# Widening the sorted token rows to 192 floats and housing the expert stage's mix and norm tiles in the rope table

A Trainium2 kernel in raw Bass, reviewed for correctness before it was run.

## The reference

~~~python
import numpy as np
import jax
import jax.numpy as jnp
def _softmax(x, axis=-1):
    return jax.nn.softmax(x, axis=axis)
def _gelu(x):
    return jax.nn.gelu(x, approximate=True)
def _silu(x):
    return jax.nn.silu(x)
def _sigmoid(x):
    return jax.nn.sigmoid(x)
def _layernorm(x, axis=-1, eps=1e-05):
    m = jnp.mean(x, axis=axis, keepdims=True)
    v = jnp.var(x, axis=axis, keepdims=True)
    return (x - m) / jnp.sqrt(v + eps)
def _scatter_add(tgt, idx, src, axis=0):
    return tgt.at[idx].add(src)
def _segment_sum(src, seg, n):
    return jax.ops.segment_sum(src, seg, n)
kernel_name = 'mk_seq_postln_d1_jaxref_r8_557d6e'
def setup_inputs(seed: int=0):
    np.random.seed(seed)
    _w = jnp.asarray
    def _L0_attn_setup():
        import math
        import jax, jax.numpy as jnp
        import numpy as np
        E = 128
        H = 16
        KVH = 8
        N_REP = H // KVH
        HD = E // H // 2
        DEPTH = 12
        LAMBDA_INIT = 0.8 - 0.6 * math.exp(-0.3 * DEPTH)
        EPS = 1e-06
        ROPE_BASE = 10000.0
        def rope_tables(T):
            inv_freq = 1.0 / ROPE_BASE ** (np.arange(0, HD, 2, dtype=np.float32) / HD)
            t = np.arange(T, dtype=np.float32)
            freqs = np.outer(t, inv_freq)
            return (jnp.asarray(np.cos(freqs)), jnp.asarray(np.sin(freqs)))
        def apply_rope(x, cos, sin):
            d = x.shape[-1] // 2
            c = cos[None, :, None, :]
            s = sin[None, :, None, :]
            x1, x2 = (x[..., :d], x[..., d:])
            return jnp.concatenate([x1 * c + x2 * s, -x1 * s + x2 * c], axis=-1)
        def causal_attn(q, k, v, scale):
            T = q.shape[1]
            mask = jnp.tril(jnp.ones((T, T), dtype=bool))
            s = jnp.einsum('bthd,bshd->bhts', q, k) * scale
            s = jnp.where(mask[None, None], s, jnp.finfo(s.dtype).min)
            p = jax.nn.softmax(s, axis=-1)
            return jnp.einsum('bhts,bshd->bthd', p, v)
        key = jax.random.key(seed)
        ks = jax.random.split(key, 10)
        s = 0.02
        return {'x': jax.random.normal(ks[0], (4, 128, E), jnp.float32), 'Wq': jax.random.normal(ks[1], (E, E), jnp.float32) * s, 'Wk': jax.random.normal(ks[2], (E, E // N_REP), jnp.float32) * s, 'Wv': jax.random.normal(ks[3], (E, E // N_REP), jnp.float32) * s, 'Wo': jax.random.normal(ks[4], (E, E), jnp.float32) * s, 'lambda_q1': jax.random.normal(ks[5], (HD,), jnp.float32) * 0.1, 'lambda_k1': jax.random.normal(ks[6], (HD,), jnp.float32) * 0.1, 'lambda_q2': jax.random.normal(ks[7], (HD,), jnp.float32) * 0.1, 'lambda_k2': jax.random.normal(ks[8], (HD,), jnp.float32) * 0.1, 'rms_w': jnp.ones((2 * HD,), jnp.float32)}
    _L0_attn_in = _L0_attn_setup()
    def _L0_ffn_setup():
        import jax, jax.numpy as jnp
        import numpy as np
        B, S, DIM, FFN, E = (4, 256, 128, 512, 8)
        key = jax.random.key(seed)
        k0, k1, k2, k3 = jax.random.split(key, 4)
        scale = 0.02
        return {'hidden_states': jax.random.normal(k0, (B, S, DIM), jnp.float32), 'router_w': jax.random.normal(k1, (DIM, E), jnp.float32) * scale, 'router_b': jnp.zeros((E,), jnp.float32), 'w1': jax.random.normal(k2, (E, DIM, 2 * FFN), jnp.float32) * scale, 'w2': jax.random.normal(k3, (E, FFN, DIM), jnp.float32) * scale}
    _L0_ffn_in = _L0_ffn_setup()
    _d = {'L0_attn_x': _L0_attn_in['x'], 'L0_attn_Wq': _L0_attn_in['Wq'], 'L0_attn_Wk': _L0_attn_in['Wk'], 'L0_attn_Wv': _L0_attn_in['Wv'], 'L0_attn_Wo': _L0_attn_in['Wo'], 'L0_attn_lambda_q1': _L0_attn_in['lambda_q1'], 'L0_attn_lambda_k1': _L0_attn_in['lambda_k1'], 'L0_attn_lambda_q2': _L0_attn_in['lambda_q2'], 'L0_attn_lambda_k2': _L0_attn_in['lambda_k2'], 'L0_attn_rms_w': _L0_attn_in['rms_w'], 'L0_ffn_router_w': _L0_ffn_in['router_w'], 'L0_ffn_router_b': _L0_ffn_in['router_b'], 'L0_ffn_w1': _L0_ffn_in['w1'], 'L0_ffn_w2': _L0_ffn_in['w2']}
    _x0 = _d['L0_attn_x']
    _d['L0_attn_x'] = jax.random.normal(jax.random.fold_in(jax.random.key(seed), 1), (8, 512, 128), dtype=_x0.dtype)
    del _x0
    return _d
def reference(L0_attn_x, L0_attn_Wq, L0_attn_Wk, L0_attn_Wv, L0_attn_Wo, L0_attn_lambda_q1, L0_attn_lambda_k1, L0_attn_lambda_q2, L0_attn_lambda_k2, L0_attn_rms_w, L0_ffn_router_w, L0_ffn_router_b, L0_ffn_w1, L0_ffn_w2):
    def _L0_attn_ref(x, Wq, Wk, Wv, Wo, lambda_q1, lambda_k1, lambda_q2, lambda_k2, rms_w):
        import math
        import jax, jax.numpy as jnp
        import numpy as np
        E = 128
        H = 16
        KVH = 8
        N_REP = H // KVH
        HD = E // H // 2
        DEPTH = 12
        LAMBDA_INIT = 0.8 - 0.6 * math.exp(-0.3 * DEPTH)
        EPS = 1e-06
        ROPE_BASE = 10000.0
        def rope_tables(T):
            inv_freq = 1.0 / ROPE_BASE ** (np.arange(0, HD, 2, dtype=np.float32) / HD)
            t = np.arange(T, dtype=np.float32)
            freqs = np.outer(t, inv_freq)
            return (jnp.asarray(np.cos(freqs)), jnp.asarray(np.sin(freqs)))
        def apply_rope(x, cos, sin):
            d = x.shape[-1] // 2
            c = cos[None, :, None, :]
            s = sin[None, :, None, :]
            x1, x2 = (x[..., :d], x[..., d:])
            return jnp.concatenate([x1 * c + x2 * s, -x1 * s + x2 * c], axis=-1)
        def causal_attn(q, k, v, scale):
            T = q.shape[1]
            mask = jnp.tril(jnp.ones((T, T), dtype=bool))
            s = jnp.einsum('bthd,bshd->bhts', q, k) * scale
            s = jnp.where(mask[None, None], s, jnp.finfo(s.dtype).min)
            p = jax.nn.softmax(s, axis=-1)
            return jnp.einsum('bhts,bshd->bthd', p, v)
        B, T, _ = x.shape
        q = (x @ Wq).reshape(B, T, 2 * H, HD)
        k = (x @ Wk).reshape(B, T, 2 * KVH, HD)
        v = (x @ Wv).reshape(B, T, KVH, 2, HD)
        cos, sin = rope_tables(T)
        q = apply_rope(q, cos, sin)
        k = apply_rope(k, cos, sin)
        q = q.reshape(B, T, H, 2, HD)
        k = k.reshape(B, T, KVH, 2, HD)
        q1, q2 = (q[:, :, :, 0], q[:, :, :, 1])
        k1, k2 = (k[:, :, :, 0], k[:, :, :, 1])
        vcat = v.reshape(B, T, KVH, 2 * HD)
        k1 = jnp.repeat(k1, N_REP, axis=2)
        k2 = jnp.repeat(k2, N_REP, axis=2)
        vcat = jnp.repeat(vcat, N_REP, axis=2)
        scale = HD ** (-0.5)
        attn1 = causal_attn(q1, k1, vcat, scale)
        attn2 = causal_attn(q2, k2, vcat, scale)
        lambda_1 = jnp.exp(jnp.sum(lambda_q1 * lambda_k1))
        lambda_2 = jnp.exp(jnp.sum(lambda_q2 * lambda_k2))
        lambda_full = lambda_1 - lambda_2 + LAMBDA_INIT
        attn = attn1 - lambda_full * attn2
        rms = jnp.sqrt(jnp.mean(attn * attn, axis=-1, keepdims=True) + EPS)
        attn = attn / rms * rms_w
        attn = attn * (1.0 - LAMBDA_INIT)
        attn = attn.reshape(B, T, H * 2 * HD)
        return attn @ Wo
    def _L0_ffn_ref(hidden_states, router_w, router_b, w1, w2):
        import jax, jax.numpy as jnp
        import numpy as np
        B, S, DIM, FFN, E = (4, 256, 128, 512, 8)
        b, s, d = hidden_states.shape
        x = hidden_states.reshape(-1, d)
        logits = x @ router_w + router_b
        route = jax.nn.softmax(logits, axis=1)
        max_prob = jnp.max(route, axis=1, keepdims=True)
        max_ind = jnp.argmax(route, axis=1)
        out = jnp.zeros_like(x)
        num_experts = w1.shape[0]
        for e in range(num_experts):
            h = x @ w1[e]
            a, g = jnp.split(h, 2, axis=1)
            y = jax.nn.silu(a) * g @ w2[e]
            out = jnp.where((max_ind == e)[:, None], y, out)
        out = out * max_prob
        return out.reshape(b, s, d)
    x = L0_attn_x
    x = _layernorm(x + _L0_attn_ref(x, L0_attn_Wq, L0_attn_Wk, L0_attn_Wv, L0_attn_Wo, L0_attn_lambda_q1, L0_attn_lambda_k1, L0_attn_lambda_q2, L0_attn_lambda_k2, L0_attn_rms_w), axis=-1)
    x = _layernorm(x + _L0_ffn_ref(x, L0_ffn_router_w, L0_ffn_router_b, L0_ffn_w1, L0_ffn_w2), axis=-1)
    return x
_drawn_inputs = setup_inputs
def setup_inputs(seed=0):
    import zlib
    import numpy as np
    out = dict(_drawn_inputs(seed))
    spreads = {'L0_attn_rms_w': (1.0, 0.6), 'L0_ffn_router_b': (0.0, 0.8)}
    factors = {'L0_attn_Wq': 3.682,
     'L0_attn_Wk': 3.663,
     'L0_attn_lambda_q1': 8.0,
     'L0_attn_lambda_k1': 8.0,
     'L0_attn_lambda_q2': 8.0,
     'L0_attn_lambda_k2': 8.0,
     'L0_ffn_router_w': 8.0,
     'L0_ffn_w1': 8.0,
     'L0_ffn_w2': 8.0}
    for name, (base, spread) in spreads.items():
        noise = np.random.default_rng([zlib.crc32(name.encode()), seed]).standard_normal(out[name].shape)
        drawn = base * np.exp(spread * noise) if base else spread * noise
        out[name] = jnp.asarray(drawn.astype(out[name].dtype))
    for name, factor in factors.items():
        out[name] = (out[name] * factor).astype(out[name].dtype)
    return out
~~~

## The kernel before

This version passed the check below.

Parts that the change does not touch are left out, as marked.

~~~python
import math
from contextlib import ExitStack
import numpy as np
import concourse.bass as bass
from concourse import mybir
F32 = mybir.dt.float32
BF16 = mybir.dt.bfloat16
U32 = mybir.dt.uint32
I32 = mybir.dt.int32
ALU = mybir.AluOpType
ACT = mybir.ActivationFunctionType
AX = mybir.AxisListType
B, T, E = 8, 512, 128
P = 128
H, KVH = 16, 8
HD = E // H // 2
NI = T // P
NX = 8
FFN = 512
NF = FFN // P
LAMBDA_INIT = 0.8 - 0.6 * math.exp(-0.3 * 12)
RMS_EPS, LN_EPS = 1e-6, 1e-5
MASKED = -1e30
BIG = 3e38
MINUS_ONES = float(np.uint32(0xBF80BF80).view(np.float32))
Q_PART = [0, 0, 0, 1, 1, 2]
K_PART = [0, 1, 2, 0, 1, 0]
TERMS = len(Q_PART)
L = 64
NB = T // L
KROWS = TERMS * HD
MAXROWS = 3
VW = 2 * HD + 1
SUPER = KVH // 2
NS = B * SUPER
CH = [0, 8, 1, 7, 2, 6, 3, 5, 4]
NC = len(CH)
NU = 2 * NC
LAG = 2
PHASES = NS + LAG
STEPS = [(0, 1), (2, 3), (3, 2), (4, 5), (5, 4), (6, 7), (7, 6), (8, 8)]
PIECES = [(0, 0, 256), (0, 256, T), (2, 448, T), (1, 64, 288), (1, 288, T), (4, 384, T), (3, 128, T), (5, 192, T),
          (6, 320, T), (7, 256, T)]
PV_AT = {3: [0], 5: [1, 2], 6: [3], 7: [4, 5], 8: [6]}
PV_TAIL_AT = {0: [7], 1: [8, 9]}
NPV = len(PIECES)
NEWTON = 15
SLOT = 256
NSLOT = B * T // SLOT + NX - 1
NTILE = B * T // P
PAD = T + SLOT
REGION = B * T + PAD
GROUP_BATCH = [B - 3, B - 2, B - 1]
FULL = [-((NX * (SLOT - 1) - T * (b + 1)) // SLOT) for b in GROUP_BATCH[:2]]
COUNT = [FULL[0], FULL[1] - FULL[0], NSLOT - FULL[1]]
FIRST = [0, FULL[0], FULL[1]]
BLOCKS = B * T // P + NX - 1 - 2 * FULL[1]
SHORT = 2 * COUNT[2] - BLOCKS
PAIRS = COUNT[2] - SHORT
ORDER = list(range(COUNT[2]))
COLUMN = list(range(FIRST[2])) + [FIRST[2] + i for i in ORDER]
WIDE = [2] * FIRST[2] + [2 if i < PAIRS else 1 for i in ORDER]
def before(j, steps):
    return sum(steps(i) for i in range(j))
def ln_before(j):
    return before(j, lambda i: 2 + 3 * WIDE[i])
def norm_before(j):
    return before(j, lambda i: WIDE[i])
def roots_before(j):
    return before(j, lambda i: 1 + WIDE[i])
def outs_before(j, par):
    return before(j, lambda i: 16 * WIDE[i] if i % 2 == par else 0)
SORTED_ROWS = NX * REGION + PAD
RING = 4
XW = E + 2
PAIR_USES = [(2, "turn_max", 1), (4, "turn_ot", 3)]
BATCH_USES = [(6, "q", -4), (8, "q2", -4), (2, "k", -3), (6, "k2", -3), (2, "v", -2)]
FOR_DVE = ("wo", "router", "rank")
CHAIN = {"turn_attn": (8, 8), "wo": (9, 8), "norm": (10, 3), "turn_x1": (10, 8), "router": (11, 2),
         "chances": (11, 6), "rank": (12, 2), "sort": (12, 6)}
CHAIN_SHORT = {"turn_attn": (8, 2), "wo": (8, 4), "norm": (8, 5), "turn_x1": (9, 1), "router": (9, 3),
               "chances": (9, 4), "rank": (9, 6), "sort": (9, 7)}
CHAIN_USES = ["turn_attn", "wo", "turn_x1", "router", "rank"]
TAIL = [("turn_ot", NS - 1)] + [(name, B - 1) for name in CHAIN_USES]
TAIL_NO = {use: n for n, use in enumerate(TAIL)}
JOBS = {"weigh": (6, 10, 3), "guess": (7, 4, 5), "stats": (9, 17, 6), "choose": (11, 9, 8), "chance": (12, 0, 2),
        "place": (12, 8, 3)}
JOBS_SHORT = {"stats": (8, 9), "choose": (9, 7), "chance": (9, 12), "place": (9, 13)}
def jobs_at(g, u):
    for b in range(B - 1):
        for name, (lag, first, steps) in JOBS.items():
            if b == B - 2 and name in JOBS_SHORT:
                lag, first = JOBS_SHORT[name]
                if (SUPER * b + lag, first) == (g, u):
                    for k in range(steps):
                        yield name, b, k
            else:
                k = (g - SUPER * b - lag) * NU + u - first
                if 0 <= k < steps:
                    yield name, b, k
def chain_at(name, g, t):
    for b in range(B - 1):
        lag, slot = (CHAIN_SHORT if b == B - 2 else CHAIN)[name]
        if (SUPER * b + lag, slot) == (g, t):
            return b
    return None
def uses(g, t):
    found = []
    for slot, name, lag in PAIR_USES:
        if slot == t and 0 <= g - lag < NS and (name, g - lag) not in TAIL_NO:
            found.append((name, g - lag))
    for slot, name, lag in BATCH_USES:
        b = (g - lag) // SUPER
        if slot == t and (g - lag) % SUPER == 0 and 1 <= b < B:
            found.append((name, b))
    for name in CHAIN_USES:
        b = chain_at(name, g, t)
        if b is not None:
            found.append((name, b))
    return found
def rings():
    nat, st, nat_out, st_out = {}, {}, 0, 0
    nat_at, st_at = [], []
    for g in range(PHASES):
        for t in range(NC):
            if g < NS:
                for u in (2 * t, 2 * t + 1):
                    nat["max", g, u] = len(nat_at)
                    nat_out += 1
                    nat_at.append(nat_out)
            if 0 <= g - LAG < NS:
                for u in (2 * t, 2 * t + 1):
                    st["exp", g - LAG, u] = len(st_at)
                    st_out += 1
                    st_at.append(st_out)
            for name, n in uses(g, t):
# ... lines 137 to 145 left out
NAT_NO, ST_NO, NAT_OUT, ST_OUT = rings()
NAT_RING, ST_RING = 3, 4
def build(nc, xT, x, wq, wv, wo, lam, rms, router_w, router_b, w12, c_rope, c_sign, c_ident, c_mask, c_tri, c_iota,
          c_rows, c_pad, out):
    with ExitStack() as ctx:
        def sb(name, shape, dt=F32):
            return ctx.enter_context(nc.sbuf_tensor(name, shape, dt))
        def bank(name, width=512):
            return ctx.enter_context(nc.psum_tensor(name, [P, width], F32))
        def sem(name):
            return ctx.enter_context(nc.semaphore(name))
        qk_parts = nc.dram_tensor("qk_parts", (B, 2, 2, SUPER * 2, TERMS, HD // 2, 4, T), BF16).ap()
        max_rows = nc.dram_tensor("max_rows", (NS, 2, 3, 2, 2, NB, L), BF16).ap()
        x_sorted = nc.dram_tensor("x_sorted", (SORTED_ROWS, XW), F32).ap()
        rope = sb("rope", [P, 4, T])
        ident = sb("ident", [P, P])
        bits = sb("bits", [P, 6, P], BF16)
# ... lines 163 to 215 left out
        x1t = sb("x1t", [P, T])
        x1_all = sb("x1_all", [P, NTILE, XW])
        BT = [P, NI, NX]
        logit = sb("logit", BT)
        less = sb("less", BT)
        chance = sb("chance", BT)
        coded = sb("coded", BT)
        chosen = sb("chosen", [P, 2, NI, NX], BF16)
        place_f = sb("place_f", BT)
        rmax = sb("rmax", [P, NI])
        rtop = sb("rtop", [P, NI])
        rsum = sb("rsum", [P, NI])
        pos_f = sb("pos_f", [P, NI])
        pos_u = sb("pos_u", [P, NTILE], U32)
        cnt4 = sb("cnt4", [P, NX])
        cnt = sb("cnt", [P, B + 1, NX], BF16)
        NG = max(COUNT)
        total = sb("total", [P, 3, NX])
        above = sb("above", [P, NX, 16])
        full = sb("full", [P, NX])
        upto = sb("upto", [P, NX, NX])
        cum = sb("cum", [P, NX])
        skip = sb("skip", [P, NX])
        moved = sb("moved", [P, NX])
        left = sb("left", [P, NX])
        used = sb("used", [P, 2, NX])
        row0 = sb("row0", [P, NX + 1])
        drow = sb("drow", [P, NX])
        last = sb("last", [P, NX + 1])
        dlast = sb("dlast", [P, NX])
        past = sb("past", [P, NG, NX])
        pm = sb("pm", [P, NG, NX])
        sums = sb("sums", [P, NG])
        sums2 = sb("sums2", [P, NG])
        es_f = sb("es_f", [P, NG])
        es_r = sb("es_r", [P, NG])
        base_f = sb("base_f", [P, NG])
        NL = COUNT[2]
        above2 = sb("above2", [P, 2, NX, 16])
        blocks = sb("blocks", [P, 2, NX])
        per2 = sb("per2", [P, 2, NX])
        upto2 = sb("upto2", [P, 2, NX, NX])
        cum2 = sb("cum2", [P, 2, NX])
        past2 = sb("past2", [P, 2, NL, NX])
        pm2 = sb("pm2", [P, 2, NL, NX])
        row02 = sb("row02", [P, 2, NX + 1])
        drow2 = sb("drow2", [P, 2, NX])
        base2 = sb("base2", [P, 2, NL])
        valid = sb("valid", [P, COUNT[2], SLOT // P], U32)
        es_i = sb("es_i", [P, NSLOT], I32)
        base_i = sb("base_i", [P, NSLOT], I32)
        pad_f = sb("pad_f", [P, NX])
        pad_i = sb("pad_i", [P, NX], I32)
        row_u = sb("row_u", [P, NSLOT, SLOT // P], U32)
        XS = RING * SLOT // P * XW
        wbuf = sb("wbuf", [P, RING, 3 * FFN])
        xr_flat = xr[:, :, :].rearrange("p i t -> p (i t)")
        xs = xr_flat[:, 0:XS].rearrange("p (n a d) -> p n a d", n=RING, a=SLOT // P)
        xst = xr_flat[:, XS:XS + 2 * SLOT].rearrange("p (n t) -> p n t", n=2)
        sa = sb("sa", [P, NF, SLOT])
        u_s = sb("u_s", [P, 2, NF, SLOT])
        ymix, ynorm = (sb(name, [P, 2, SLOT // P, E]) for name in ("ymix", "ynorm"))
        bst2 = sb("bst2", [P, SLOT // P, 6])
        bag2 = sb("bag2", [P, 2, SLOT // P, 2])
        var2 = sb("var2", [P, 2, SLOT // P])
        rstd2 = sb("rstd2", [P, 2, SLOT // P])
        shift2 = sb("shift2", [P, 2, SLOT // P])
        banks = [bank(f"bank{i}") for i in range(8)]
        nat_b, st_b, pv_b = banks[0:3], banks[3:7], banks[7]
        s_wq = sem("s_wq")
        s_wv = sem("s_wv")
        s_bits = sem("s_bits")
        s_sign = sem("s_sign")
        s_rope = sem("s_rope")
        s_const = sem("s_const")
        s_kminus = sem("s_kminus")
        s_xt = sem("s_xt")
        s_xn = sem("s_xn")
        s_half = sem("s_half")
        s_mzero = sem("s_mzero")
        s_vzero = sem("s_vzero")
        s_lam = sem("s_lam")
        s_lexp = sem("s_lexp")
        s_won = sem("s_won")
        s_first = sem("s_first")
        s_xr = sem("s_xr")
        s_split = [sem("s_split_q"), sem("s_split_k")]
        s_written = [sem("s_written_q"), sem("s_written_k")]
        s_vaug = sem("s_vaug")
        s_qd = [sem(f"s_qd{i}") for i in range(SUPER)]
        s_kd = [sem(f"s_kd{i}") for i in range(SUPER)]
        s_nat = sem("s_nat")
        s_nfree = sem("s_nfree")
        s_mt = sem("s_mt")
        s_msp = sem("s_msp")
        s_mw = sem("s_mw")
        s_mrow = [sem(f"s_mrow{i}") for i in range(SUPER)]
        s_st = sem("s_st")
        s_sfree = sem("s_sfree")
        s_pv = sem("s_pv")
        s_ot = sem("s_ot")
        s_rl = sem("s_rl")
        s_post = sem("s_post")
        s_rstd = sem("s_rstd")
        s_ss = sem("s_ss")
        s_newton = sem("s_newton")
        s_bn = sem("s_bn")
        s_x1 = sem("s_x1")
        s_tail = sem("s_tail")
        s_tfree = sem("s_tfree")
        s_zero = sem("s_zero")
        s_rt = sem("s_rt")
        s_rexp = sem("s_rexp")
        s_total = sem("s_total")
        s_pos = sem("s_pos")
        s_group = sem("s_group")
        s_es = sem("s_es")
        s_base = sem("s_base")
        s_valid = sem("s_valid")
        s_pad = sem("s_pad")
        s_spare = sem("s_spare")
        s_padded = sem("s_padded")
        s_scat = [sem(f"s_scat{i}") for i in range(3)]
# ... lines 339 to 351 left out
        RT_STEPS = 12
# ... lines 353 to 391 left out
        ALL_CONST = 16 * len(consts)
        TERMS_OF = [sorted(enumerate(parts_of), key=lambda of: of[1]) for parts_of in (Q_PART, K_PART)]
        PART_DONE = [1, 3, 4]
        HALF = [slice(0, T // 2), slice(T // 2, T)]
# ... lines 396 to 408 left out
        STORED = 16 * TERMS
        LOADED = 16 * 2
        MAXED = 16 * 2
# ... lines 412 to 493 left out
        def _(pe):
# ... lines 495 to 591 left out
            def use(name, n):
# ... lines 593 to 619 left out
                elif name == "turn_x1":
                    wait(pe, s_x1, 4 * n + 4)
                    for i in range(NI):
                        m = pe.transpose(bk[:, i * P:(i + 1) * P], x1_all[:, NI * n + i, 0:E], ident[:, :])
                elif name == "router":
                    emptied(pe, "turn_x1", n)
# ... lines 626 to 741 left out
        def _(act):
            nc.scalar.dma_start(wq_s[:, :, :], wq).then_inc(s_wq, 16)
            nc.scalar.dma_start(sign[:, :, :], c_sign).then_inc(s_sign, 16)
            nc.scalar.dma_start(rope[:, :, :], c_rope).then_inc(s_rope, 16)
            nc.scalar.dma_start(wv_s[:, :], wv).then_inc(s_wv, 16)
            def exp(s, u):
# ... lines 748 to 837 left out
            def normalise(j):
# ... lines 839 to 841 left out
                for a in range(WIDE[j]):
                    nc.scalar.activation(ynorm[:, n % 2, a, :], ymix[:, n % 2, a, :], ACT.Identity,
                                         bias=shift2[:, n % 2, a:a + 1],
                                         scale=rstd2[:, n % 2, a:a + 1]).then_inc(s_norm, 1)
# ... lines 846 to 870 left out
        def _(pool):
# ... lines 872 to 879 left out
            def turn(bn, i):
                wait(pool, s_xt, 16 * (bn + 1))
                if i == 0 and bn > 1:
                    wait(pool, s_st, ST_NO["k2", bn - 1] + 1)
                nc.gpsimd.tensor_tensor(xr[:, i, :], xt_s[:, :], rope[:, i, :], ALU.mult).then_inc(s_xr, 1)
            def split(bn, a, k):
                wait(pool, s_split[a], 4 * bn + k)
# ... lines 887 to 901 left out
                n = 4 * s
                wait(pool, s_mt, 2 * (s + 1))
                if s:
                    wait(pool, s_sfree, ST_OUT[ST_NO["turn_max", s - 1]])
                nc.gpsimd.tensor_copy(msplit[:, :, 0, :], src).then_inc(s_msp, 1)
                wait(pool, s_msp, n + 1)
                nc.gpsimd.tensor_tensor(mrest[:, :, :], src, msplit[:, :, 0, :], ALU.subtract).then_inc(s_msp, 1)
                wait(pool, s_msp, n + 2)
                nc.gpsimd.tensor_copy(msplit[:, :, 1, :], mrest[:, :, :]).then_inc(s_msp, 1)
                wait(pool, s_msp, n + 3)
                nc.gpsimd.tensor_tensor(msplit[:, :, 2, :], mrest[:, :, :], msplit[:, :, 1, :], ALU.subtract)\
                    .then_inc(s_msp, 1)
            NH = NI * KVH * 2
            def over_total(b):
                wait(pool, s_rl, 3 * b + 3)
                wait(pool, s_post, 4 * b)
                nc.gpsimd.tensor_tensor(at[:, :, :],
                                        on_s[:, :, :, :, :].rearrange("p i k r (j v) -> p (i k r j) v", v=VW)
                                        [:, :, 0:2 * HD],
                                        rl[:, :].unsqueeze(2).to_broadcast([P, 2 * NH, 2 * HD]), ALU.mult)\
                    .then_inc(s_post, 1)
            def difference(b):
                wait(pool, s_post, 4 * b + 1)
                pair = at[:, :, :].rearrange("p (n j) v -> p n j v", j=2)
                nc.gpsimd.tensor_tensor(dif[:, :, :], pair[:, :, 0, :], pair[:, :, 1, :], ALU.add).then_inc(s_post, 1)
            def square(b):
                wait(pool, s_post, 4 * b + 2)
                nc.gpsimd.tensor_tensor(sq[:, :, :], dif[:, :, :], dif[:, :, :], ALU.mult).then_inc(s_post, 1)
            def inverse_root(b):
                n = NEWTON * b
                for k in range(3):
                    m = n + 3 + 4 * k
                    wait(pool, s_newton, m)
                    nc.gpsimd.tensor_tensor(ny[:, :], rinv[:, :], rinv[:, :], ALU.mult).then_inc(s_newton, 1)
                    wait(pool, s_newton, m + 1)
                    nc.gpsimd.tensor_tensor(ny[:, :], ny[:, :], nv[:, :], ALU.mult).then_inc(s_newton, 1)
                    wait(pool, s_newton, m + 2)
                    nc.gpsimd.tensor_scalar(ny[:, :], ny[:, :], 1.5, None, ALU.add).then_inc(s_newton, 1)
                    wait(pool, s_newton, m + 3)
                    nc.gpsimd.tensor_tensor(rinv[:, :], rinv[:, :], ny[:, :], ALU.mult).then_inc(s_newton, 1)
            def rms_norm(b):
                wait(pool, s_newton, NEWTON * (b + 1))
                wait(pool, s_post, 4 * b + 3)
                if b:
                    wait(pool, s_sfree, ST_OUT[ST_NO["turn_attn", b - 1]])
                nc.gpsimd.tensor_tensor(dn[:, :, :], dif[:, :, :],
                                        rinv[:, :].unsqueeze(2).to_broadcast([P, NH, 2 * HD]), ALU.mult)\
                    .then_inc(s_post, 1)
            def layer_norm(b):
                wait(pool, s_bn, 8 * b + 8)
                wait(pool, s_rstd, 2 * b)
                wait(pool, s_x1, 4 * b)
                nc.gpsimd.tensor_scalar(vare[:, :], bag[:, :, 1], LN_EPS, None, ALU.add).then_inc(s_rstd, 1)
                wait(pool, s_rstd, 2 * b + 1)
                nc.gpsimd.tensor_tensor(rstd[:, :], vare[:, :], half[:, 0:NI], ALU.pow).then_inc(s_rstd, 1)
                wait(pool, s_rstd, 2 * b + 2)
                for i in range(NI):
                    nc.gpsimd.tensor_scalar(x1_all[:, NI * b + i, 0:E], res[:, i, :], bag[:, i, 0:1], rstd[:, i:i + 1],
                                            ALU.subtract, ALU.mult).then_inc(s_x1, 1)
            def sort(b):
                wait(pool, s_x1, NI * (b + 1))
                pool.wait_ge(s_zero, 3)
                wait(pool, s_rt, RT_STEPS * b + 10)
                wait(pool, s_pos, b + 1)
                if b == B - 1:
                    wait(pool, s_padded, 16 * NX)
                for n in range(NI * b, NI * b + NI):
                    nc.gpsimd.indirect_dma_start(out=x_sorted,
                                                 out_offset=bass.IndirectOffsetOnAxis(pos_u[:, n:n + 1], 0),
                                                 in_=x1_all[:, n, :], in_offset=None)\
                        .then_inc(s_scat[max(0, b - GROUP_BATCH[0])], 16)
            pool.wait_ge(s_vzero, 3)
            for g in range(PHASES):
                for t in range(NC):
                    if t == 0 and 0 <= g - 1 < NS:
                        split_max(g - 1)
                    for a in range(2):
                        b = batch_of(g, a - 3)
                        if b and t < 4:
                            split(b, a, t)
                    b = batch_of(g, -4)
                    if b and t < 4:
                        turn(b, t)
                    b = batch_of(g, 6)
                    if b is not None:
                        if t == 6:
                            over_total(b)
                        if t == 7:
                            difference(b)
                    b = batch_of(g, 7)
                    if b is not None and t == 1:
                        square(b)
                    if b is not None and t == 5:
                        inverse_root(b)
                    if b is not None and t == 6:
                        rms_norm(b)
                    b = chain_at("norm", g, t)
                    if b is not None:
                        layer_norm(b)
                    b = chain_at("sort", g, t)
                    if b is not None:
                        sort(b)
            def scatter(j):
                pool.wait_ge(s_norm, norm_before(j + 1))
                for a in range(WIDE[j]):
                    nc.gpsimd.indirect_dma_start(out=out, out_offset=bass.IndirectOffsetOnAxis(row_u[:, j, a:a + 1], 0),
                                                 in_=ynorm[:, j % 2, a, :], in_offset=None)\
                        .then_inc(s_outs[j % 2], 16)
            def spread(j):
                par, w = j % 2, WIDE[j]
                pool.wait_ge(s_ln, ln_before(j + 1))
                wait(pool, s_norm, norm_before(j - 1))
                nc.gpsimd.tensor_tensor(rstd2[:, par, 0:w], var2[:, par, 0:w], half[:, 0:w], ALU.pow).then_inc(s_rs2, 1)
                pool.wait_ge(s_rs2, roots_before(j) + 1)
                for a in range(w):
                    nc.gpsimd.tensor_scalar(shift2[:, par, a:a + 1], bag2[:, par, a, 0:1], rstd2[:, par, a:a + 1],
                                            -1.0, ALU.mult, ALU.mult).then_inc(s_rs2, 1)
            pool.wait_ge(s_rstd, 2 * B - 1)
            nc.gpsimd.tensor_tensor(rstd[:, :], vare[:, :], half[:, 0:NI], ALU.pow).then_inc(s_rstd, 1)
            spread(0)
            spread(1)
            scatter(0)
            scatter(1)
            sort(B - 1)
            spread(2)
            spread(3)
            scatter(2)
            for j in range(4, NSLOT - 2):
                spread(j)
                scatter(j - 1)
            scatter(NSLOT - 3)
            spread(NSLOT - 2)
            spread(NSLOT - 1)
            scatter(NSLOT - 2)
            scatter(NSLOT - 1)
        @block.vector
        def _(dve):
            V = nc.vector
            V.memset(cnt[:, 0, :], 0.0).then_inc(s_zero, 1)
            V.memset(last[:, NX:NX + 1], 0.0).then_inc(s_zero, 1)
            V.memset(row0[:, NX:NX + 1], float(NX * REGION)).then_inc(s_mzero, 1)
            V.memset(row02[:, :, NX:NX + 1], float(NX * REGION)).then_inc(s_mzero, 1)
# ... lines 1044 to 1054 left out
            for i in range(4):
                V.tensor_tensor(xr[:, i, :], xt_s[:, :], rope[:, i, :], ALU.mult).then_inc(s_xr, 1)
            V.memset(mr[:, :, :, :, :].rearrange("p a r i n -> p (a r i n)"), -BIG).then_inc(s_mzero, 1)
            for a in range(2):
                for k in range(2):
                    first_rest(a, k)
            NH = NI * KVH * 2
            def head_constants():
# ... lines 1063 to 1072 left out
                V.tensor_scalar(wo_n[:, :], wo_s[:, :], rms_c[:, 0:1], None, ALU.mult).then_inc(s_won, 1)
                V.tensor_copy(x1_all[:, :, E + 1].bitcast(U32), io_token).then_inc(s_zero, 1)
            def first_guess(b, k):
                n = NEWTON * b
# ... lines 1077 to 1107 left out
                    wait(dve, s_mt, 2 * (s - 1))
                wait(dve, s_nat, no + 1)
                V.tensor_reduce(mr[:, s % 2, u % 2, i, i:i + NB],
                                nat_b[no % NAT_RING][:, :].rearrange("p (n t) -> p n t", t=L), AX.X, ALU.max)\
                    .then_inc(s_nfree, 1)
            def pair_max(s):
                wait(dve, s_nfree, NAT_OUT[NAT_NO["max", s, NU - 1]])
                wait(dve, s_msp, 4 * (s - 2) + 2)
                V.tensor_reduce(mt[:, s % 2, :, 0, ::-1], mr[:, s % 2, :, 0:NB, 0:NB], AX.X, ALU.max).then_inc(s_mt, 1)
                V.tensor_reduce(mt[:, s % 2, :, 1, :], mr[:, s % 2, :, 1:NC, NB:2 * NB], AX.X, ALU.max).then_inc(s_mt, 1)
            def take(name, n):
                if name not in FOR_DVE:
                    return
                bk, done, no, free = place(name, n)
                wait(dve, done, no + 1)
                if name == "wo":
                    wait(dve, s_xn, 16 * (n + 1))
                    wait(dve, s_x1, 4 * n)
                    V.tensor_tensor(res[:, :, :], bk[:, :].rearrange("p (i d) -> p i d", i=NI), xn[:, :, :],
                                    ALU.add).then_inc(free, 1)
                elif name == "router":
                    wait(dve, s_rt, RT_STEPS * n)
                    V.tensor_tensor(logit[:, :, :], bk[:, :].rearrange("p (i d) -> p i d", i=NI)[:, :, 0:NX],
                                    over(rb_s[:, :], BT, 1), ALU.add).then_inc(free, 1)
                else:
                    if n in GROUP_BATCH:
                        V.tensor_copy(total[:, n - GROUP_BATCH[0], :], bk[:, NI * NX:NI * NX + NX]).then_inc(s_total, 1)
                    V.tensor_tensor(coded[:, :, :], bk[:, 0:NI * NX].rearrange("p (i e) -> p i e", i=NI),
                                    over(io_region, BT, 1), ALU.add).then_inc(free, 1)
            def stats(b, k):
                if k < NI:
                    emptied(dve, "wo", b)
                    V.bn_stats(bst[:, k, :], res[:, k, :]).then_inc(s_bn, 1)
                else:
                    wait(dve, s_bn, 8 * b + 4)
                    if k == NI:
                        dve.nop(nofuse=True)
                    for i in (2 * (k - NI), 2 * (k - NI) + 1):
                        V.bn_aggr(bag[:, i, :], bst[:, i, :]).then_inc(s_bn, 1)
            def choose(b, k):
                n, new = RT_STEPS * b, chosen[:, b % 2, :, :]
                wait(dve, s_rt, n + k)
                if k == 0:
                    emptied(dve, "router", b)
                    V.tensor_reduce(rmax[:, :], logit[:, :, :], AX.X, ALU.max).then_inc(s_rt, 1)
                elif k == 1:
                    wait(dve, s_rexp, b)
                    V.tensor_tensor(less[:, :, :], logit[:, :, :], over(rmax[:, :], BT, 2), ALU.subtract)\
                        .then_inc(s_rt, 1)
                elif k == 2:
                    V.tensor_tensor(coded[:, :, :], logit[:, :, :], over(rmax[:, :], BT, 2), ALU.is_equal)\
                        .then_inc(s_rt, 1)
                elif k == 3:
                    V.tensor_tensor(place_f[:, :, :], coded[:, :, :], over(io_code, BT, 1), ALU.mult).then_inc(s_rt, 1)
                elif k == 4:
                    V.tensor_reduce(rtop[:, :], place_f[:, :, :], AX.X, ALU.max).then_inc(s_rt, 1)
                elif k == 5:
                    V.tensor_tensor(new, place_f[:, :, :], over(rtop[:, :], BT, 2), ALU.is_equal).then_inc(s_rt, 1)
                elif k == 6:
                    V.tensor_reduce(cnt4[:, :], new.rearrange("p i e -> p e i"), AX.X, ALU.add).then_inc(s_rt, 1)
                else:
                    dve.wait_ge(s_zero, 3)
                    V.tensor_tensor(cnt[:, b + 1, :], cnt[:, b, :], cnt4[:, :], ALU.add).then_inc(s_rt, 1)
            def chance_of(b, k):
                wait(dve, s_rt, RT_STEPS * b + 8 + k)
                if k == 0:
                    wait(dve, s_rexp, b + 1)
                    V.tensor_reduce(rsum[:, :], chance[:, :, :], AX.X, ALU.add).then_inc(s_rt, 1)
                else:
                    V.reciprocal(x1_all[:, NI * b:NI * b + NI, E], rsum[:, :]).then_inc(s_rt, 1)
            def place_of(b, k):
                wait(dve, s_rt, RT_STEPS * b + 10 + k)
                if k == 0:
                    emptied(dve, "rank", b)
                    V.tensor_tensor(place_f[:, :, :], coded[:, :, :], chosen[:, b % 2, :, :], ALU.mult)\
                        .then_inc(s_rt, 1)
                elif k == 1:
                    V.tensor_reduce(pos_f[:, :], place_f[:, :, :], AX.X, ALU.add).then_inc(s_rt, 1)
                else:
                    V.tensor_copy(pos_u[:, NI * b:NI * b + NI], pos_f[:, :]).then_inc(s_pos, 1)
                    if b in GROUP_BATCH[:2]:
                        group(GROUP_BATCH.index(b))
            def job(name, b, k):
                if name == "weigh":
                    weigh(b, k)
                elif name == "guess":
                    first_guess(b, k)
                elif name == "stats":
                    stats(b, k)
                elif name == "choose":
                    choose(b, k)
                elif name == "chance":
                    chance_of(b, k)
                else:
                    place_of(b, k)
            group_steps = [0]
            def step(ins):
                group_steps[0] += 1
                ins.then_inc(s_group, 1)
                dve.wait_ge(s_group, group_steps[0])
            def group(i):
                j0, n, per = FIRST[i], COUNT[i], [P, COUNT[i], NX]
                wait(dve, s_total, i + 1)
                step(V.tensor_tensor(above[:, :, :], over(total[:, i, :], [P, NX, 16], 2),
                                     over(io_floor, [P, NX, 16], 1), ALU.is_gt))
                step(V.tensor_reduce(full[:, :], above[:, :, :], AX.X, ALU.add))
                if i:
                    step(V.tensor_tensor(full[:, :], full[:, :], used[:, i - 1, :], ALU.subtract))
                step(V.tensor_tensor(upto[:, :, :], over(full[:, :], [P, NX, NX], 1), io_upto, ALU.mult))
                step(V.tensor_reduce(cum[:, :], upto[:, :, :], AX.X, ALU.add))
                step(V.tensor_tensor(past[:, 0:n, :], over(cum[:, :], per, 1), over(io_j[:, 0:n], per, 2), ALU.is_le))
                step(V.tensor_reduce(es_f[:, 0:n], past[:, 0:n, :], AX.X, ALU.add))
                step(V.tensor_scalar(es_r[:, 0:n], es_f[:, 0:n], float(NX - 1), float(P), ALU.min, ALU.mult))
                V.tensor_copy(es_i[:, j0:j0 + n], es_r[:, 0:n]).then_inc(s_es, 1)
                step(V.tensor_tensor(skip[:, :], cum[:, :], full[:, :], ALU.subtract))
                shift_by = skip
                if i:
                    step(V.tensor_tensor(moved[:, :], skip[:, :], used[:, i - 1, :], ALU.subtract))
                    shift_by = moved
                step(V.scalar_tensor_tensor(row0[:, 0:NX], shift_by[:, :], -float(SLOT), io_region, ALU.mult, ALU.add))
                step(V.tensor_tensor(drow[:, :], row0[:, 1:NX + 1], row0[:, 0:NX], ALU.subtract))
                step(V.tensor_tensor(pm[:, 0:n, :], past[:, 0:n, :], over(drow[:, :], per, 1), ALU.mult))
                step(V.tensor_reduce(sums[:, 0:n], pm[:, 0:n, :], AX.X, ALU.add))
# ... lines 1231 to 1335 left out
            def last_norm():
                wait(dve, s_rstd, 2 * B)
                for i in range(NI):
                    V.tensor_scalar(x1_all[:, NI * b7 + i, 0:E], res[:, i, :], bag[:, i, 0:1], rstd[:, i:i + 1],
                                    ALU.subtract, ALU.mult).then_inc(s_x1, 1)
            def take_x(j):
# ... lines 1342 to 1344 left out
            def mix(j):
# ... lines 1346 to 1355 left out
                for a in range(w):
                    V.scalar_tensor_tensor(ymix[:, par, a, :], banks[5 + par][:, a * P:(a + 1) * P],
                                           xs[:, n, a, E:E + 1], xs[:, n, a, 0:E], ALU.mult, ALU.add)\
                        .then_inc(s_ln, 1)
                wait(dve, s_ln, m + 1 + w)
                for a in range(w):
                    V.bn_stats(bst2[:, a, :], ymix[:, par, a, :]).then_inc(s_ln, 1)
                wait(dve, s_ln, m + 1 + 2 * w)
                dve.nop(nofuse=True)
# ... lines 1365 to 1421 left out
def kernel(L0_attn_x, L0_attn_Wq, L0_attn_Wk, L0_attn_Wv, L0_attn_Wo, L0_attn_lambda_q1, L0_attn_lambda_k1,
# ... lines 1423 to 1439 left out
    cos, sin = np.cos(freqs).astype(f).T, np.sin(freqs).astype(f).T
    rope = np.stack([cos[0], sin[0], cos[1], sin[1]])
    sign = np.where(d.ravel() < 2, 1, -1)[None, None, :]
    before = (np.arange(P)[:, None] < np.arange(P)[None, :]).astype(f)
# ... lines 1444 to 1460 left out
    arrays = {
# ... lines 1462 to 1465 left out
        "rms": np.tile(np.asarray(L0_attn_rms_w), H)[:, None],
        "router_w": np.asarray(L0_ffn_router_w), "router_b": np.asarray(L0_ffn_router_b),
        "w12": np.concatenate([np.asarray(L0_ffn_w1), w2.reshape(NX, NF, P, E).transpose(0, 2, 1, 3)
                               .reshape(NX, P, NF * E)], 2).reshape(NX * P, 3 * FFN),
        "c_rope": np.broadcast_to(rope, (P,) + rope.shape), "c_sign": np.broadcast_to(sign, (P, 2, P)).astype(f), "c_ident": np.eye(P, dtype=f),
        "c_mask": np.concatenate([np.eye(P)[:, None], unit, causal, turned], 1).astype(ml_dtypes.bfloat16),
        "c_tri": np.stack([before, np.ones((P, P), f)], 1).astype(ml_dtypes.bfloat16), "c_iota": iota,
        "c_rows": spare.astype(np.uint32),
        "c_pad": np.zeros((PAD, XW), f),
    }
    arrays = {"in_" + k: np.ascontiguousarray(v) for k, v in arrays.items()}
    nc = bacc.Bacc("TRN2", target_bir_lowering=False, num_devices=1)
    args = [nc.dram_tensor(k, v.shape, mybir.dt.from_np(v.dtype), kind="ExternalInput").ap()
            for k, v in arrays.items()]
    args.append(nc.dram_tensor("out_dram", (B * T + NSLOT * SLOT, E), F32, kind="ExternalOutput").ap())
# ... lines 1481 to 1484 left out
~~~

## The change

The rows that are scattered into `x_sorted` and gathered back grow from 130 to 192 floats, so each is 768 bytes, three whole 256-byte units, instead of 520. The extra columns of `x1_all` are cleared once on GpSimd so that a scatter never sends unwritten bytes. To pay for part of the wider `x1_all`, `ymix` and `ynorm` lose their own allocations and become views of `rope`, which nothing needs once the last batch has been rotated.

~~~diff
--- before.py
+++ after.py
@@ -71,9 +71,9 @@
 def outs_before(j, par):
     return before(j, lambda i: 16 * WIDE[i] if i % 2 == par else 0)
 SORTED_ROWS = NX * REGION + PAD
 RING = 4
-XW = E + 2
+XW = 3 * E // 2
 PAIR_USES = [(2, "turn_max", 1), (4, "turn_ot", 3)]
 BATCH_USES = [(6, "q", -4), (8, "q2", -4), (2, "k", -3), (6, "k2", -3), (2, "v", -2)]
 FOR_DVE = ("wo", "router", "rank")
 CHAIN = {"turn_attn": (8, 8), "wo": (9, 8), "norm": (10, 3), "turn_x1": (10, 8), "router": (11, 2),
@@ -273,9 +273,10 @@
         xs = xr_flat[:, 0:XS].rearrange("p (n a d) -> p n a d", n=RING, a=SLOT // P)
         xst = xr_flat[:, XS:XS + 2 * SLOT].rearrange("p (n t) -> p n t", n=2)
         sa = sb("sa", [P, NF, SLOT])
         u_s = sb("u_s", [P, 2, NF, SLOT])
-        ymix, ynorm = (sb(name, [P, 2, SLOT // P, E]) for name in ("ymix", "ynorm"))
+        ymix, ynorm = (rope[:, 2 * i:2 * i + 2, :].rearrange("p n (a d) -> p n a d", a=T // E)[:, :, 0:SLOT // P, :]
+                       for i in range(2))
         bst2 = sb("bst2", [P, SLOT // P, 6])
         bag2 = sb("bag2", [P, 2, SLOT // P, 2])
         var2 = sb("var2", [P, 2, SLOT // P])
         rstd2 = sb("rstd2", [P, 2, SLOT // P])
@@ -959,9 +960,9 @@
                     nc.gpsimd.tensor_scalar(x1_all[:, NI * b + i, 0:E], res[:, i, :], bag[:, i, 0:1], rstd[:, i:i + 1],
                                             ALU.subtract, ALU.mult).then_inc(s_x1, 1)
             def sort(b):
                 wait(pool, s_x1, NI * (b + 1))
-                pool.wait_ge(s_zero, 3)
+                pool.wait_ge(s_zero, 4)
                 wait(pool, s_rt, RT_STEPS * b + 10)
                 wait(pool, s_pos, b + 1)
                 if b == B - 1:
                     wait(pool, s_padded, 16 * NX)
@@ -970,8 +971,9 @@
                                                  out_offset=bass.IndirectOffsetOnAxis(pos_u[:, n:n + 1], 0),
                                                  in_=x1_all[:, n, :], in_offset=None)\
                         .then_inc(s_scat[max(0, b - GROUP_BATCH[0])], 16)
             pool.wait_ge(s_vzero, 3)
+            pool.memset(x1_all[:, :, E + 2:XW], 0.0).then_inc(s_zero, 1)
             for g in range(PHASES):
                 for t in range(NC):
                     if t == 0 and 0 <= g - 1 < NS:
                         split_max(g - 1)
@@ -1165,9 +1167,9 @@
                     V.tensor_tensor(new, place_f[:, :, :], over(rtop[:, :], BT, 2), ALU.is_equal).then_inc(s_rt, 1)
                 elif k == 6:
                     V.tensor_reduce(cnt4[:, :], new.rearrange("p i e -> p e i"), AX.X, ALU.add).then_inc(s_rt, 1)
                 else:
-                    dve.wait_ge(s_zero, 3)
+                    dve.wait_ge(s_zero, 4)
                     V.tensor_tensor(cnt[:, b + 1, :], cnt[:, b, :], cnt4[:, :], ALU.add).then_inc(s_rt, 1)
             def chance_of(b, k):
                 wait(dve, s_rt, RT_STEPS * b + 8 + k)
                 if k == 0:
~~~

## The check

The check is the build for the chip, then a run in the instruction-level simulator with its race detector on. The run must end, and the outputs must be finite and agree with the reference within bounds. The ways it can end:

A. it passes
B. a data race: two accesses to the same memory (SBUF, PSUM or DRAM) that nothing orders, a PSUM bank conflict among them
C. a semaphore race: a wait that different increments can meet, or an increment or clear that is not ordered with a wait and can change what the wait sees
D. deadlock or hang: instructions wait on each other for ever, whether the build finds the cycle, the simulator stops, or the run times out
E. NaN or inf turns up in an output or on the way
F. wrong values: finite, but they differ from the reference by more than the check allows
G. a read of memory that was never written or still holds another tile's data, or an access out of bounds
H. the build refuses the kernel: no space, an operand or instruction that the hardware rules do not allow, or a check of the builder such as low-precision accumulation
I. the chip stops the program with an error

## The review, before the run

The riskiest part is the new lifetime of `rope`, then the `s_zero` counts, then space.

**Views on `rope`.** `rope` is `[P, 4, T]`. Each view takes two of its rows, splits 512 into a=4 by d=128 and keeps a=0..1. The result is `[P, 2, 2, 128]`, the old shape. `ymix` lies in rows 0–1 and `ynorm` in rows 2–3, so the two are disjoint. The indexing `[:, par, a, :]` is unchanged.

**Last reader of `rope` against the first `ymix` write.**
- The visible readers are the DVE start-up loop and `turn`, `tensor_tensor(xr[:, i, :], xt_s[:, :], rope[:, i, :], ALU.mult)`.
- `turn(7, 3)` runs at g = 4·7−4 = 24.
- Expert work for group 0 can only start after `place_of(5)`, at g = 4·5+12 = 32.
- Between the two, PE consumes `s_xr` for batch 7, and DVE reduces score tiles built from it at g = 28 and later.
- `mix` also reads `xs`, which lies inside `xr`. The gather into `xs` already had to follow the `turn` instructions that read `rope` and wrote `xr`.
- `ynorm` is written by ACT from `ymix`, later still. Its double-buffer rules are unchanged.

**Overlay in `xr`.** XS = 4·2·192 = 1536, and xst takes 512 more, for 2048 = 4·T exactly. `xs` now covers `xr` rows 0–2 and `xst` covers row 3. Before, `xs` ended at 1040 and `xst` at 1552, so each already touched those rows. No new pair of users appears.

**Unwritten bytes.** The scatter reads `x1_all[:, n, :]`, now 192 columns. Columns 0–127 come from the layer norm, 128 from the reciprocal, 129 from the token copy, and 130–191 from the new memset. The memset precedes the Pool loop, and `sort` waits for it. `c_pad` is `np.zeros((PAD, XW), f)`, so the padding rows widen too.

**`s_zero`.** DVE gives three increments: `cnt`, `last` and the token column. Pool gives one. Both visible waits ask for 4, the total, so no subset of increments can meet them. A remaining wait for 3 in the omitted lines would be ambiguous. The visible consumers do not need one: PE's rank work follows `s_rt`, which follows the DVE wait.

**Memset against the DVE token copy.** Both write `x1_all` with no order between them in the printed lines, but to columns 130–191 and 129. The bytes are disjoint, and a conflict would arise only if strided accesses were compared by their outer bounds.

**Hang.** The memset stands behind `pool.wait_ge(s_vzero, 3)`, which the old Pool stream already passed. It depends on nothing in the loop, so the raised waits are met early.

**Space.** `x1_all` grows by 32·62·4 = 7936 bytes per partition, and the removed tiles return 4096. The net cost is 3840 bytes. The Trainium skill's page "SBUF — State Buffer" gives about 208 KiB usable per partition. The omitted allocations prevent a full sum. That space was recovered at all suggests a tight budget.

**DRAM and indices.** `x_sorted` has 8·4864+768 = 39680 rows of 768 bytes, about 30 MB. The visible offsets count rows (`pos_u`, `io_region`), so the row pitch follows `XW`. The output rows are `E` wide and untouched.

**Numerics.** The mix reads `xs[:, n, a, 0:E]` and column E, and the transpose reads `0:E`. The padding columns enter no visible arithmetic.

The least trusted place is the SBUF budget, with hidden users of `s_zero` or `rope` next.

Chances: A 0.83, B 0.05, C 0.02, D 0.01, E 0.01, F 0.02, G 0.01, H 0.05, I 0.00.

Forecast: A

## The result

The version passed the check. It also gave the right result on a Trainium2 chip.

## An earlier try

An earlier version of this change failed with a semaphore race:

~~~text
SemaphoreRace: Pool (I-17141) waits for semaphore $152 s_zero >= 1, which can be met by DVE (I-18378) (incremented it to 1) and also by Pool (I-17139) (incremented it to 3): on hardware the wait may pass after either.
~~~

From that version to this one:

~~~diff
--- before.py
+++ after.py
@@ -967,19 +967,18 @@
                 if b == B - 1:
                     wait(pool, s_padded, 16 * NX)
                 for n in range(NI * b, NI * b + NI):
                     nc.gpsimd.indirect_dma_start(out=x_sorted,
                                                  out_offset=bass.IndirectOffsetOnAxis(pos_u[:, n:n + 1], 0),
                                                  in_=x1_all[:, n, :], in_offset=None)\
                         .then_inc(s_scat[max(0, b - GROUP_BATCH[0])], 16)
             pool.wait_ge(s_vzero, 3)
             pool.memset(x1_all[:, :, E + 2:XW], 0.0).then_inc(s_zero, 1)
-            pool.wait_ge(s_zero, 1)
             for g in range(PHASES):
                 for t in range(NC):
                     if t == 0 and 0 <= g - 1 < NS:
                         split_max(g - 1)
                     for a in range(2):
                         b = batch_of(g, a - 3)
                         if b and t < 4:
                             split(b, a, t)
                     b = batch_of(g, -4)
~~~

## Which parts matter

Each of these was run through the same check:

- the change without its part at lines 963 to 963 (from `pool.wait_ge(s_zero, 3)`) of the kernel before: passed the check
- the change without its part at lines 974 to 974 (from `for g in range(PHASES):`) of the kernel before: deadlocked ("DeadlockException: Deadlock detected! / simulate(): machine quiescent with 42 timeline(s) still parked — deadlock: /   core 0 I-15298: parked on SemWait { wait: SyncWait { sync_type: semaphore, id: 139, ant_name: Some("s_st"), wait_mode: sem_ge_imm, wait_value: Some(220), wait_reg: None }, receive_overhead_ns: 4 }")
- the change without its part at lines 1169 to 1169 (from `dve.wait_ge(s_zero, 3)`) of the kernel before: passed the check

## Why

**The `s_zero` count.** DVE raises `s_zero` three times: the memsets of `cnt` and `last`, and the token copy into column `E + 1`. The change adds one increment from Pool, `pool.memset(x1_all[:, :, E + 2:XW], 0.0).then_inc(s_zero, 1)`. That makes four, and both printed waits ask for 4, so neither can be met before every increment has landed.

The earlier try had `pool.wait_ge(s_zero, 1)` right after the memset. The tool found it could be met by DVE's increment to 1 or by Pool's to 3, so it did not prove that the memset was done. Nothing in the Pool loop needs that proof before `sort`, so the line could go.

**The memset.** With it left out and the waits still at 4, the run deadlocks.
- In code order DVE meets the count first, in `choose(0, 7)`: JOBS gives phase 11, half-step 9 + 7 = 16. Pool's first `sort` comes later, at phase 12, slot 6.
- DVE therefore waits for a fourth increment that no instruction gives.
- The one printed parked timeline waits for `s_st` to reach 220. Its engine is not named, and the lines linking it to DVE are left out.

This shows a count that cannot be met. It does not show what unwritten columns would do: dropping the memset and putting both waits back to 3 was not run.

**Either wait left at 3.** Each run passed, so neither raise is needed while the other stands.
- For `sort`, the scatter is also behind `wait(pool, s_rt, RT_STEPS * b + 10)`. The ninth and tenth `s_rt` steps of the batch follow `choose` step 7, where DVE has waited for 4.
- That the wait for 3 itself drew no report suggests that it already came after all four. The likely path is `split_max(11)` at phase 12, slot 0, which waits for `s_mt` from DVE's `pair_max(11)`.
- For DVE, `pair_max` has `wait(dve, s_msp, 4 * (s - 2) + 2)`, which needs Pool work issued after the memset.
- The DVE call order is partly left out, so these two paths are inferred. Both waits at 3 together was not run.

**`ymix` and `ynorm` on `rope`.** `rope[:, 2 * i:2 * i + 2, :]` gives rows 0–1 and rows 2–3, so the views are disjoint. A slice `i:i + 2` would have put half of `ynorm` on half of `ymix` (not run). The last printed reader of `rope` is `turn(7, 3)`, in phase 24. Group 0 needs `place_of(5, 2)`, in phase 32, before its gathers can be addressed. The race detector accepted the reuse; the gather lines are left out.

**`xs` and `xst` in `xr`.** XS is 4·2·192 = 1536, and `xst` adds 512, for 2048 = 4·T. The declaration of `xr` is left out; if it has the four rows of `T` that its printed uses name, the row width is at its limit, and 193 would run past the end.

**Disjoint writers.** DVE's token copy writes column 129 and Pool's memset writes 130–191, with no order between them in the printed lines. The pass confirms that the detector found no conflict.

**Space.** `x1_all` grows by 7936 bytes per partition and the removed tiles return 4096. The build accepted the net 3840. Whether the old allocations would have fitted beside the wider rows was not run.

## On a chip

The version also gave the right result on a Trainium2 chip. One right run cannot show every order of increments: the tool message on the earlier try says that on hardware such a wait "may pass after either". Whether the wider rows move faster is shown by nothing printed here.

## The review in hindsight

The forecast was right. The step closest to the earlier failure was the full-total argument: "Both visible waits ask for 4, the total, so no subset of increments can meet them." The earlier try failed exactly where a wait asked for less than the total with nothing ordering the rest.

The lifetime of `rope`, worked out by phase numbers, and the sum of 2048 floats for `xs` and `xst` were sound closings too.

One sentence is too strong: "A remaining wait for 3 in the omitted lines would be ambiguous." Two runs, each with one printed wait left at 3, passed. A partial count is ambiguous only if some increment is still unordered with the wait. The printed `wait(dve, s_msp, 4 * (s - 2) + 2)` already pointed to DVE following Pool's memset by that time, so the sentence needed an exception, at least for a wait that all four are already ordered before.

## What to carry to other kernels

When a change adds an increment from another engine to a shared semaphore, list every increment and every wait again. A wait for the full total cannot be met by only some of the increments; a wait for less, placed where increments of different engines are still unordered, can be a semaphore race even straight after the engine's own increment. Raising waits without the instruction that feeds them deadlocks. When a buffer is moved onto another, find the last reader and the first new writer by trip number, find the waits that order the one before the other (trip numbers alone do not order engines), and check that the views stay disjoint and inside the host tile.
